# Layer 1 front end: gate logits folded into the query projection matmul, with the softplus steps rescheduled around it

A Trainium2 kernel in raw Bass, reviewed for correctness before it was run.

## The reference

~~~python
import numpy as np
import jax
import jax.numpy as jnp
def _softmax(x, axis=-1):
    return jax.nn.softmax(x, axis=axis)
def _gelu(x):
    return jax.nn.gelu(x, approximate=True)
def _silu(x):
    return jax.nn.silu(x)
def _sigmoid(x):
    return jax.nn.sigmoid(x)
def _layernorm(x, axis=-1, eps=1e-05):
    m = jnp.mean(x, axis=axis, keepdims=True)
    v = jnp.var(x, axis=axis, keepdims=True)
    return (x - m) / jnp.sqrt(v + eps)
def _scatter_add(tgt, idx, src, axis=0):
    return tgt.at[idx].add(src)
def _segment_sum(src, seg, n):
    return jax.ops.segment_sum(src, seg, n)
kernel_name = 'mk_prb_d2_jaxref_r8_b16a71'
def setup_inputs(seed: int=0):
    np.random.seed(seed)
    _w = jnp.asarray
    def _L0_attn_setup():
        import jax, jax.numpy as jnp
        import numpy as np
        EPS = 1.1920929e-07
        def _rms(x):
            return x * jax.lax.rsqrt(jnp.mean(x * x, axis=-1, keepdims=True) + EPS)
        key = jax.random.key(seed)
        k0, k1, k2, k3 = jax.random.split(key, 4)
        B, S, D, DFF = (4, 256, 256, 1024)
        x = jax.random.normal(k0, (B, S, D), dtype=jnp.float32)
        w_qkv = jax.random.normal(k1, (3 * D, D), dtype=jnp.float32) * 0.02
        w_swiglu = jax.random.normal(k2, (2 * DFF, D), dtype=jnp.float32) * 0.02
        w_out = jax.random.normal(k3, (D, DFF), dtype=jnp.float32) * 0.02
        return {'x': x, 'w_qkv': w_qkv, 'w_swiglu': w_swiglu, 'w_out': w_out}
    _L0_attn_in = _L0_attn_setup()
    def _L0_ffn_setup():
        import jax, jax.numpy as jnp
        import numpy as np
        B, S, H = (2, 256, 256)
        E, I = (32, 128)
        SI = 512
        K = 4
        G = 4
        TKG = 2
        SCALE = 2.5
        def _relu2(v):
            r = jax.nn.relu(v)
            return r * r
        key = jax.random.key(seed)
        ks = jax.random.split(key, 7)
        w = 0.02
        return {'x': jax.random.normal(ks[0], (B, S, H), jnp.float32), 'gate_w': jax.random.normal(ks[1], (H, E), jnp.float32) * w, 'e_bias': jax.random.normal(ks[2], (E,), jnp.float32) * 0.01, 'Wu': jax.random.normal(ks[3], (E, H, I), jnp.float32) * w, 'Wd': jax.random.normal(ks[4], (E, I, H), jnp.float32) * w, 'Wsu': jax.random.normal(ks[5], (H, SI), jnp.float32) * w, 'Wsd': jax.random.normal(ks[6], (SI, H), jnp.float32) * w}
    _L0_ffn_in = _L0_ffn_setup()
    def _L1_attn_setup():
        import jax, jax.numpy as jnp
        import numpy as np
        import math
        EPS = float(jnp.finfo(jnp.float32).eps)
        ROPE_BASE = 10000.0
        B, S, D_MODEL, H = (2, 256, 256, 16)
        D_K = D_MODEL // H
        def _rope_tables(seq_len, d_k, dtype):
            inv_freq = 1.0 / ROPE_BASE ** (jnp.arange(0, d_k, 2, dtype=dtype) / d_k)
            ang = jnp.arange(seq_len, dtype=dtype)[:, None] * inv_freq[None, :]
            cos = jnp.concatenate([jnp.cos(ang), jnp.cos(ang)], axis=-1)
            sin = jnp.concatenate([jnp.sin(ang), jnp.sin(ang)], axis=-1)
            return (cos, sin)
        def _rotate_half(x):
            half = x.shape[-1] // 2
            return jnp.concatenate([-x[..., half:], x[..., :half]], axis=-1)
        key = jax.random.key(seed)
        ks = jax.random.split(key, 5)
        scale = 1.0 / math.sqrt(D_MODEL)
        return {'X': jax.random.normal(ks[0], (B, S, D_MODEL), dtype=jnp.float32), 'Wq_w': jax.random.normal(ks[1], (D_MODEL, D_MODEL), dtype=jnp.float32) * scale, 'Wq_b': jax.random.normal(ks[2], (D_MODEL,), dtype=jnp.float32) * 0.01, 'Wo_w': jax.random.normal(ks[3], (D_MODEL, D_MODEL), dtype=jnp.float32) * scale, 'Wo_b': jax.random.normal(ks[4], (D_MODEL,), dtype=jnp.float32) * 0.01, 'rms_w': jnp.ones((D_MODEL,), dtype=jnp.float32)}
    _L1_attn_in = _L1_attn_setup()
    def _L1_ffn_setup():
        import jax, jax.numpy as jnp
        import numpy as np
        B, S, DIM = (2, 256, 256)
        INTER = 176
        E = 8
        K = 2
        SHARED = 1
        ROUTE_SCALE = 1.0
        def _expert(xt, w1, w2, w3, cw=None):
            h = jax.nn.silu((xt @ w1.T).astype(jnp.float32)) * (xt @ w3.T).astype(jnp.float32)
            if cw is not None:
                h = cw[:, None] * h
            return h.astype(xt.dtype) @ w2.T
        key = jax.random.key(seed)
        ks = jax.random.split(key, 9)
        bf = lambda k, shape: (jax.random.normal(k, shape, dtype=jnp.float32) * 0.02).astype(jnp.bfloat16)
        return {'x': jax.random.normal(ks[0], (B, S, DIM), dtype=jnp.float32).astype(jnp.bfloat16), 'gate_w': jax.random.normal(ks[1], (E, DIM), dtype=jnp.float32) * 0.02, 'gate_b': jax.random.normal(ks[2], (E,), dtype=jnp.float32) * 0.01, 'w1': bf(ks[3], (E, INTER, DIM)), 'w2': bf(ks[4], (E, DIM, INTER)), 'w3': bf(ks[5], (E, INTER, DIM)), 'sw1': bf(ks[6], (SHARED * INTER, DIM)), 'sw2': bf(ks[7], (DIM, SHARED * INTER)), 'sw3': bf(ks[8], (SHARED * INTER, DIM))}
    _L1_ffn_in = _L1_ffn_setup()
    _d = {'L0_attn_x': _L0_attn_in['x'], 'L0_attn_w_qkv': _L0_attn_in['w_qkv'], 'L0_attn_w_swiglu': _L0_attn_in['w_swiglu'], 'L0_attn_w_out': _L0_attn_in['w_out'], 'L0_ffn_gate_w': _L0_ffn_in['gate_w'], 'L0_ffn_e_bias': _L0_ffn_in['e_bias'], 'L0_ffn_Wu': _L0_ffn_in['Wu'], 'L0_ffn_Wd': _L0_ffn_in['Wd'], 'L0_ffn_Wsu': _L0_ffn_in['Wsu'], 'L0_ffn_Wsd': _L0_ffn_in['Wsd'], 'L1_attn_Wq_w': _L1_attn_in['Wq_w'], 'L1_attn_Wq_b': _L1_attn_in['Wq_b'], 'L1_attn_Wo_w': _L1_attn_in['Wo_w'], 'L1_attn_Wo_b': _L1_attn_in['Wo_b'], 'L1_attn_rms_w': _L1_attn_in['rms_w'], 'L1_ffn_gate_w': _L1_ffn_in['gate_w'], 'L1_ffn_gate_b': _L1_ffn_in['gate_b'], 'L1_ffn_w1': _L1_ffn_in['w1'], 'L1_ffn_w2': _L1_ffn_in['w2'], 'L1_ffn_w3': _L1_ffn_in['w3'], 'L1_ffn_sw1': _L1_ffn_in['sw1'], 'L1_ffn_sw2': _L1_ffn_in['sw2'], 'L1_ffn_sw3': _L1_ffn_in['sw3']}
    _x0 = _d['L0_attn_x']
    _d['L0_attn_x'] = jax.random.normal(jax.random.fold_in(jax.random.key(seed), 1), (16, 256, 256), dtype=_x0.dtype)
    del _x0
    return _d
def reference(L0_attn_x, L0_attn_w_qkv, L0_attn_w_swiglu, L0_attn_w_out, L0_ffn_gate_w, L0_ffn_e_bias, L0_ffn_Wu, L0_ffn_Wd, L0_ffn_Wsu, L0_ffn_Wsd, L1_attn_Wq_w, L1_attn_Wq_b, L1_attn_Wo_w, L1_attn_Wo_b, L1_attn_rms_w, L1_ffn_gate_w, L1_ffn_gate_b, L1_ffn_w1, L1_ffn_w2, L1_ffn_w3, L1_ffn_sw1, L1_ffn_sw2, L1_ffn_sw3):
    def _L0_attn_ref(x, w_qkv, w_swiglu, w_out):
        import jax, jax.numpy as jnp
        import numpy as np
        EPS = 1.1920929e-07
        def _rms(x):
            return x * jax.lax.rsqrt(jnp.mean(x * x, axis=-1, keepdims=True) + EPS)
        qkv = _rms(x) @ w_qkv.T
        q, k, v = jnp.split(qkv, 3, axis=-1)
        q = _rms(q)
        k = _rms(k)
        w = jnp.exp(k)
        kv_cum = jnp.cumsum(w * v, axis=1)
        w_cum = jnp.cumsum(w, axis=1)
        y = jax.nn.sigmoid(q) * (kv_cum / (w_cum + 1e-06))
        uv = y @ w_swiglu.T
        u, g = jnp.split(uv, 2, axis=-1)
        return x + u * jax.nn.silu(g) @ w_out.T
    def _L0_ffn_ref(x, gate_w, e_bias, Wu, Wd, Wsu, Wsd):
        import jax, jax.numpy as jnp
        import numpy as np
        B, S, H = (2, 256, 256)
        E, I = (32, 128)
        SI = 512
        K = 4
        G = 4
        TKG = 2
        SCALE = 2.5
        def _relu2(v):
            r = jax.nn.relu(v)
            return r * r
        orig_shape = x.shape
        h = x.reshape(-1, H)
        T = h.shape[0]
        logits = h @ gate_w
        scores = jax.nn.sigmoid(logits)
        sfc = scores + e_bias[None, :]
        per_group = sfc.reshape(T, G, E // G)
        group_scores = jnp.sum(jax.lax.top_k(per_group, 2)[0], axis=-1)
        _, gidx = jax.lax.top_k(group_scores, TKG)
        group_mask = jnp.sum(jax.nn.one_hot(gidx, G, dtype=sfc.dtype), axis=1)
        score_mask = jnp.repeat(group_mask, E // G, axis=-1)
        sfc_masked = jnp.where(score_mask > 0, sfc, 0.0)
        _, topk_idx = jax.lax.top_k(sfc_masked, K)
        topk_w = jnp.take_along_axis(scores, topk_idx, axis=1)
        topk_w = topk_w / (jnp.sum(topk_w, axis=-1, keepdims=True) + 1e-20)
        topk_w = topk_w * SCALE
        combine = jnp.zeros((T, E), scores.dtype).at[jnp.arange(T)[:, None], topk_idx].add(topk_w)
        up = jnp.einsum('th,ehi->tei', h, Wu)
        act = _relu2(up)
        routed = jnp.einsum('tei,te,eih->th', act, combine, Wd)
        shared = _relu2(h @ Wsu) @ Wsd
        out = (routed + shared).reshape(orig_shape)
        return out
    def _L1_attn_ref(X, Wq_w, Wq_b, Wo_w, Wo_b, rms_w):
        import jax, jax.numpy as jnp
        import numpy as np
        import math
        EPS = float(jnp.finfo(jnp.float32).eps)
        ROPE_BASE = 10000.0
        B, S, D_MODEL, H = (2, 256, 256, 16)
        D_K = D_MODEL // H
        def _rope_tables(seq_len, d_k, dtype):
            inv_freq = 1.0 / ROPE_BASE ** (jnp.arange(0, d_k, 2, dtype=dtype) / d_k)
            ang = jnp.arange(seq_len, dtype=dtype)[:, None] * inv_freq[None, :]
            cos = jnp.concatenate([jnp.cos(ang), jnp.cos(ang)], axis=-1)
            sin = jnp.concatenate([jnp.sin(ang), jnp.sin(ang)], axis=-1)
            return (cos, sin)
        def _rotate_half(x):
            half = x.shape[-1] // 2
            return jnp.concatenate([-x[..., half:], x[..., :half]], axis=-1)
        pre_X = X
        ms = jnp.mean(X * X, axis=-1, keepdims=True)
        Xn = X * jax.lax.rsqrt(ms + EPS) * rms_w
        b, s, _ = X.shape
        Q = (Xn @ Wq_w.T + Wq_b).reshape(b, s, H, D_K).transpose(0, 2, 1, 3)
        K = Q
        V = Q
        cos, sin = _rope_tables(s, D_K, X.dtype)
        Qr = Q * cos + _rotate_half(Q) * sin
        Kr = K * cos + _rotate_half(K) * sin
        A = jnp.einsum('bhqd,bhkd->bhqk', Qr, Kr) / math.sqrt(D_K)
        causal = jnp.tril(jnp.ones((s, s), dtype=bool))
        A = jnp.where(causal, A, -jnp.inf)
        A = jax.nn.softmax(A, axis=-1)
        O = jnp.einsum('bhqk,bhkd->bhqd', A, V)
        O = O.transpose(0, 2, 1, 3).reshape(b, s, H * D_K)
        O = O @ Wo_w.T + Wo_b
        return pre_X + O
    def _L1_ffn_ref(x, gate_w, gate_b, w1, w2, w3, sw1, sw2, sw3):
        import jax, jax.numpy as jnp
        import numpy as np
        B, S, DIM = (2, 256, 256)
        INTER = 176
        E = 8
        K = 2
        SHARED = 1
        ROUTE_SCALE = 1.0
        def _expert(xt, w1, w2, w3, cw=None):
            h = jax.nn.silu((xt @ w1.T).astype(jnp.float32)) * (xt @ w3.T).astype(jnp.float32)
            if cw is not None:
                h = cw[:, None] * h
            return h.astype(xt.dtype) @ w2.T
        Bx, Sx, D = x.shape
        xt = x.reshape(-1, D)
        T = xt.shape[0]
        scores = xt.astype(jnp.float32) @ gate_w.T
        scores = jnp.sqrt(jax.nn.softplus(scores))
        biased = scores + gate_b
        _, idx = jax.lax.top_k(biased, K)
        weights = jnp.take_along_axis(scores, idx, axis=1) * ROUTE_SCALE
        cw = jnp.einsum('tk,tke->te', weights, jax.nn.one_hot(idx, E, dtype=jnp.float32))
        y = jnp.zeros((T, D), dtype=xt.dtype)
        for e in range(E):
            y = y + _expert(xt, w1[e], w2[e], w3[e], cw[:, e])
        z = _expert(xt, sw1, sw2, sw3)
        return (y + z).reshape(Bx, Sx, D)
    x = L0_attn_x
    xn = _layernorm(x, axis=-1)
    x = x + _L0_attn_ref(xn, L0_attn_w_qkv, L0_attn_w_swiglu, L0_attn_w_out) + _L0_ffn_ref(xn, L0_ffn_gate_w, L0_ffn_e_bias, L0_ffn_Wu, L0_ffn_Wd, L0_ffn_Wsu, L0_ffn_Wsd)
    xn = _layernorm(x, axis=-1)
    x = x + _L1_attn_ref(xn, L1_attn_Wq_w, L1_attn_Wq_b, L1_attn_Wo_w, L1_attn_Wo_b, L1_attn_rms_w) + _L1_ffn_ref(xn, L1_ffn_gate_w, L1_ffn_gate_b, L1_ffn_w1, L1_ffn_w2, L1_ffn_w3, L1_ffn_sw1, L1_ffn_sw2, L1_ffn_sw3)
    return x
_drawn_inputs = setup_inputs
def setup_inputs(seed=0):
    import zlib
    import numpy as np
    out = dict(_drawn_inputs(seed))
    spreads = {'L1_attn_rms_w': (1.0, 0.6)}
    factors = {'L0_attn_w_qkv': 8.0,
     'L0_attn_w_swiglu': 8.0,
     'L0_attn_w_out': 8.0,
     'L0_ffn_gate_w': 3.318,
     'L0_ffn_e_bias': 7.972,
     'L0_ffn_Wu': 3.391,
     'L0_ffn_Wd': 3.107,
     'L1_attn_Wq_b': 129.28,
     'L1_attn_Wo_b': 164.271,
     'L1_ffn_gate_w': 200.0,
     'L1_ffn_gate_b': 200.0,
     'L0_ffn_Wsu': 7.936,
     'L0_ffn_Wsd': 7.186}
    for name, (base, spread) in spreads.items():
        noise = np.random.default_rng([zlib.crc32(name.encode()), seed]).standard_normal(out[name].shape)
        drawn = base * np.exp(spread * noise) if base else spread * noise
        out[name] = jnp.asarray(drawn.astype(out[name].dtype))
    for name, factor in factors.items():
        out[name] = (out[name] * factor).astype(out[name].dtype)
    return out
~~~

## The kernel before

This version passed the check below.

Parts that the change does not touch are left out, as marked.

~~~python
from contextlib import ExitStack
import concourse.bass as bass
from concourse import mybir
F32 = mybir.dt.float32
F32R = mybir.dt.float32r
BF16 = mybir.dt.bfloat16
I32 = mybir.dt.int32
U32 = mybir.dt.uint32
ALU = mybir.AluOpType
ACT = mybir.ActivationFunctionType
AX = mybir.AxisListType.X
P = 128
D = 256
KT = D // P
T = 4096
CH = 512
NCH = T // CH
TP = CH // P
NT = T // P
E0, TOP0, I0 = 32, 4, 128
G0 = 4
EG = E0 // G0
SCALE0 = 2.5
NB = (T * TOP0 + E0 * (P - 1)) // P + 1
SLOTS = NB * P
UG = 1024
SI = 512
# ... lines 28 to 32 left out
DK = D // H1
LN_EPS = 1e-5
RMS_EPS = 1.1920929e-07
class Shared:
    pass
class Chain:
    def __init__(self, eng, sem, per_round, done=None):
        self.eng, self.sem, self.per_round, self.done = eng, sem, per_round, done
        self.base, self.n = 0, 0
# ... lines 42 to 53 left out
def route_tokens(nc, k, st):
    sem, sb = k.sem, lambda name, shape, dt=F32: k.sb(st, name, shape, dt)
    E, K = E0, TOP0
# ... lines 57 to 100 left out
    with nc.Block() as block:
        @block.sync
        def _(sp):
# ... lines 104 to 107 left out
            for tile, name in consts:
                sp.dma_start(tile[:], k.io[name]).then_inc(k.consts_in, 16)
            sp.dma_start(gate_w[:], k.io["gate_w0"].rearrange("(f p) e -> p f e", p=P)).then_inc(w_in, 16)
            sp.dma_start(bias[:], k.io["bias0"]).then_inc(w_in, 16)
            sp.wait_ge(zeros_ok, 1)
# ... lines 113 to 141 left out
        def _(act):
            with act.Fori(0, NCH // 2) as i:
                for u in range(2):
# ... lines 145 to 150 left out
                    act.wait_ge(dve_own, k.DVE_A * c)
                    nc.scalar.activation(expn[:], logits[u][:, 0:TP * E], ACT.Exp, scale=-1.0).then_inc(exp_ok, 1)
        @block.tensor
        def _(pe):
# ... lines 155 to 180 left out
        def _(dve):
# ... lines 182 to 185 left out
            with nc.allow_low_precision("0 and 1 are exact in bf16"):
                v.memset(count[:], 0.0)
                v.memset(beats[:], 0.0)
                with dve.Fori(0, NCH // 2) as i:
                    for u in range(2):
# ... lines 191 to 198 left out
                        own.link(v.bn_aggr(mv[:, TP - 1], stats[:, TP - 1]))
                        v.tensor_scalar(var[:, u], mv[:, :, 1], LN_EPS, None, ALU.add).then_inc(var_ok, 1)
                        dve.wait_ge(rstd_ok, c + 1)
                        dve.wait_ge(xn_out[u], 16 * i)
                        dve.wait_ge(turned, KT * c)
                        for t in range(TP):
                            v.tensor_scalar(xn[:, u, t], x_t[:, u, t], mv[:, t, 0:1], rstd[:, u, t:t + 1],
                                            ALU.subtract, ALU.mult).then_inc(xn_ok, 1)
                        dve.wait_ge(exp_ok, c + 1)
                        own.link(v.tensor_scalar(biased[:].rearrange("p t e -> p (t e)"), expn[:], 1.0, None, ALU.add))
                        own.link(v.reciprocal(score[:], biased[:]))
# ... lines 210 to 275 left out
def mix_tokens(nc, k, st):
# ... lines 277 to 304 left out
    NS, SW = UG // P + SI // P, UG // P
# ... lines 306 to 322 left out
    QKV = {1: 0, 2: 1, 5: 2, 6: 3}
    CUM = {3: 0, 4: 1, 7: 2, 8: 3}
    ORDER = {1: 0, 2: 1, 3: 2, 4: 3, 5: 4, 6: 5, 7: 6, 8: 7, 10: 8}
# ... lines 326 to 332 left out
    with nc.Block() as block:
# ... lines 334 to 371 left out
        def _(pool):
# ... lines 373 to 376 left out
            def qkv(n, t, u):
                pool.wait_ge(qkm_ok, TP * n + t + 1)
                g.tensor_tensor(qk_pow[:], qk_mean[:], k.power[:, 0:2], ALU.pow).then_inc(qkp_ok, 1)
                pool.wait_ge(exp_ok, TP * n + t + 1)
                pool.sem_inc(stand, 1)
                g.tensor_scalar(eq[:, t], eq[:, t], 1.0, None, ALU.add).then_inc(eq1_ok, 1)
            def prologue():
                norm(0, 0, 0)
# ... lines 385 to 387 left out
            def body(c, i, u, more):
# ... lines 389 to 397 left out
                for s in range(NS):
# ... lines 399 to 401 left out
                    for _ in range(2):
                        if done < TP * TOP0:
                            t, j = divmod(done, TOP0)
                            g.indirect_dma_start(k.dram["xg"], bass.IndirectOffsetOnAxis(ap=slots[:, u, done:done + 1], axis=0),
                                                 xn[:, u, t], None).then_inc(scattered[u], 16)
                            done += 1
                assert done == TP * TOP0
            chunks(pool, body, prologue)
        @block.scalar
        def _(act):
# ... lines 412 to 418 left out
            def qkv(n, t):
# ... lines 420 to 425 left out
                a.activation(eq[:, t], prep_a[:, 0:D], ACT.Exp, scale=qk_scale[:, 0:1])
                a.activation(wv[:, t, D:2 * D], prep_a[:, D:2 * D], ACT.Exp, scale=qk_scale[:, 1:2]).then_inc(exp_ok, 1)
            def turn(n):
                act.wait_ge(prep_mm, 9 * n + 9)
# ... lines 430 to 451 left out
        def _(pe):
# ... lines 453 to 486 left out
            def up(c, u, s):
                pe.wait_ge(h_ok, NS * c + max(s - 1, 0))
                if s == 0:
                    pe.wait_ge(yT_ok, 2 * c + 2)
# ... lines 491 to 521 left out
        def _(dve):
# ... lines 523 to 534 left out
            def qkv(n, t, u):
# ... lines 536 to 539 left out
                v.tensor_tensor(qk_scale[:], qk_pow[:], rms_pm[:, u, t], ALU.mult).then_inc(scale_ok, 1)
                dve.wait_ge(exp_ok, TP * n + t + 1)
                v.scalar_tensor_tensor(wv[:, t, 0:D], prep_b[:, 0:D], rms[:, u, t:t + 1], wv[:, t, D:2 * D],
                                       ALU.mult, ALU.mult).then_inc(prep_read, 1)
# ... lines 544 to 559 left out
            def body(c, i, u, more):
                own_s.begin(c)
                for s in range(NS):
                    dve.wait_ge(gate_ok, NS * c + s + 1)
                    if s < SW:
                        own_s.link(v.scalar_tensor_tensor(gated[:, s % 2], gate[:, s % 2], 1.0, stream[s % 2][1][:], ALU.add, ALU.mult))
                        dve.wait_ge(down_ok, NS * c + max(s - 2, 0))
                        v.scalar_tensor_tensor(h[:, s % 3], gated[:, s % 2], 0.5, stream[s % 2][0][:], ALU.mult, ALU.mult).then_inc(h_ok, 1)
                    else:
# ... lines 569 to 583 left out
def expert_blocks(nc, k, st):
    sem, sb = k.sem, lambda name, shape, dt=F32: k.sb(st, name, shape, dt)
    AHEAD, RING = 6, 3
# ... lines 587 to 597 left out
    NQ = NB // 2
    STEPS = 6
    FIRST = 3
    LOOPS = (NQ - FIRST - AHEAD) // STEPS
# ... lines 602 to 743 left out
class Banks:
    def __init__(self, sem, tag, plan):
# ... lines 746 to 751 left out
        self.drained = [sem(f"{tag}_drained{b}") for b in range(8)]
    def fill(self, eng, name, c):
        bank, nth = self.at[name]
        eng.wait_ge(self.drained[bank], c * self.per_round[bank] + nth)
        return bank
    def full(self, ins, name):
        ins.then_inc(self.filled[self.at[name][0]], 1)
    def read(self, eng, name, c):
        bank, nth = self.at[name]
        eng.wait_ge(self.filled[bank], c * self.per_round[bank] + nth + 1)
        return bank
    def drain(self, ins, name):
        ins.then_inc(self.drained[self.at[name][0]], 1)
    def passed(self, eng, name, c):
        bank, nth = self.at[name]
        eng.wait_ge(self.drained[bank], c * self.per_round[bank] + nth + 1)
# ... lines 768 to 770 left out
def load_layer1(nc, k, pool):
# ... lines 772 to 778 left out
    for f in range(KT):
        for tile, name in ((k.w1, "w1"), (k.w3, "w3")):
            g.dma_start(tile[:, f, 0:ROWS1], k.io[name][f * P:(f + 1) * P]).then_inc(k.layer1_in, 16)
            n += 16
    full = ROWS1 // P
    g.dma_start(k.w2[:, 0:full], k.io["w2"][0:full * P].rearrange("(s p) d -> p s d", p=P)).then_inc(k.layer1_in, 16)
    g.dma_start(k.w2[0:ROWS1 - full * P, full], k.io["w2"][full * P:ROWS1]).then_inc(k.layer1_in, 16)
    assert n + 32 == k.NLAYER1
def layer1(nc, k, st):
    sem, sb = k.sem, lambda name, shape, dt=F32: k.sb(st, name, shape, dt)
    K = TOP0
    yk = sb("l_yk", [P, TP, K, D])
    x1 = sb("l_x1", [P, TP, D])
    xn = sb("l_xn", [P, TP, D])
    res = sb("l_res", [P, TP, D])
    slots = sb("l_slots", [P, TP * K], I32)
    w4 = sb("l_w4", [P, TP * K])
    stats = sb("l_stats", [P, TP, 6])
    mv = sb("l_mv", [P, TP, 2])
    var = sb("l_var", [P, TP])
    rstd = sb("l_rstd", [P, TP])
    ssx = sb("l_ssx", [P, TP])
    ms = sb("l_ms", [P, TP])
    rms = sb("l_rms", [P, TP])
    xh = sb("l_xh", [P, KT, CH], F32R)
    xl = sb("l_xl", [P, KT, CH], F32R)
    wqh, wql = sb("l_wqh", [P, KT, D], F32R), sb("l_wql", [P, KT, D], F32R)
    woh, wol = sb("l_woh", [P, KT, D], F32R), sb("l_wol", [P, KT, D], F32R)
    rms_w = sb("l_rms_w", [P, KT])
    bq, bo = sb("l_bq", [P, D]), sb("l_bo", [P, D])
    gate_w = sb("l_gate_w", [P, KT, E1])
    gwh, gwl = sb("l_gwh", [P, KT, E1], F32R), sb("l_gwl", [P, KT, E1], F32R)
    gate_b = sb("l_gate_b", [P, E1])
    root = sb("l_root", [P, TP * E1])
    absx, expx, wplus, lnw, zero, dif, score, biased = (sb(f"l_g{n}", [P, TP, E1]) for n in range(8))
    spos = sb("l_spos", [P, TP, E1])
    top8 = sb("l_top8", [P, TP, 8])
    index8 = sb("l_index8", [P, TP, 8], U32)
    chosen = sb("l_chosen", [P, TP, TOP1])
    onehot = sb("l_onehot", [P, TP, E1])
    onehot2 = sb("l_onehot2", [P, TP, E1])
    cw = sb("l_cw", [P, TP, E1])
    cwT = sb("l_cwT", [E1, CH])
    cb = sb("l_cb", [P, ROUTED1, CH])
    v_aug = sb("l_v", [P, TP, H1, DK + 1])
    cos, sin = sb("l_cos", [P, TP, DK]), sb("l_sin", [P, TP, DK])
    qr = sb("l_qr", [P, TP, H1, DK])
    rot = sb("l_rot", [P, TP, H1, DK])
    squares = rot[:].rearrange("p t h d -> p t (h d)")
    qa = sb("l_qa", [P, 2, H1, 64], F32R)
    kb = sb("l_kb", [P, 2, H1, 64], F32R)
    qaT = sb("l_qaT", [P, H1 // 2, S1], F32R)
    kbT = sb("l_kbT", [P, H1 // 2, S1], F32R)
    mx = sb("l_mx", [P, 2, 2, H1 // 2])
    pt0 = sb("l_pt0", [P, 2, 4, S1])
    wq = pt0[:, 0].rearrange("p (f a) n -> p f (a n)", f=KT)[:, :, 0:D]
    wo = pt0[:, 1].rearrange("p (f a) n -> p f (a n)", f=KT)[:, :, 0:D]
    pt1 = sb("l_pt1", [P, 2, 4, P])
# ... lines 837 to 843 left out
    SLOT = [ROUTED1 + n for n in range(SLOTS1 - ROUTED1)] + list(range(ROUTED1))
    WORK = [("ffn", 0), ("ffn", 1), ("split", 0)]
    turns = iter(range(2, SLOTS1))
    for b in range(2):
        WORK += [("sides", b)]
        if b == 0:
            WORK += [("weights", 0)]
        WORK += [("ffn", next(turns)), ("scores", b, 0), ("scores", b, 1)]
        if b == 1:
            WORK += [("turn_out", 0)]
        WORK += [("ffn", next(turns)), ("scores", b, 2), ("scores", b, 3), ("ffn", next(turns)), ("again", b)]
        WORK += [("ffn", next(turns)), ("probs", b, 0), ("probs", b, 1)]
        if b == 0:
            WORK += [("split", 1)]
        WORK += [("ffn", next(turns)), ("values", b, 0), ("probs", b, 2), ("probs", b, 3)]
        if b == 0:
            WORK += [("values", b, 1)]
    WORK += [("ffn", next(turns)), ("values", 1, 1), ("ffn", SLOTS1), ("turn_out", 1), ("ffn", SLOTS1 + 1)]
    assert next(turns, None) is None
    assert [w[1] for w in WORK if w[0] == "ffn"] == list(range(SLOTS1 + 2))
    GROUPS = [(g, kind, par, pp) for g in range(2) for kind, par, pp in
              [("two", 0, 0), ("two", 1, 0), ("two", 0, 1), ("two", 1, 1), ("four", 0, None), ("four", 1, None)]]
    SIDES = [(name, n) for n in range(4) for name in ("kb", "qa")]
    plan, turn = [], [0]
    def put(name):
        plan.append((name, 3 + turn[0] % 3))
        turn[0] += 1
    for f in range(KT):
        put(f"x{f}")
    put("logits")
    for t in range(TP):
        put(f"q{t}")
    for what, *at in WORK:
        if what == "ffn" and at[0] == 1:
            put("a1")
            put("b1")
        elif what == "ffn" and at[0] < SLOTS1:
            plan += [(f"a{at[0]}", 6), (f"b{at[0]}", 7)]
        if what == "weights":
            put("cw")
        if what == "sides":
            for name, n in SIDES:
                put(f"{name}{at[0]}{n}")
        if what == "scores":
            for n in range(3 * at[1], 3 * at[1] + 3):
                put(f"s{at[0]}{n}")
        if what == "again":
            for n in range(4):
                put(f"qm{at[0]}{n}")
        if what == "probs":
            for n in range(3 * at[1], 3 * at[1] + 3):
                put(f"p{at[0]}{n}")
        if what == "values":
            plan.append((f"o{at[0]}{at[1]}", 2))
        if what == "turn_out":
            put(f"oT{at[0]}")
    plan += [("acc0", 0), ("acc1", 1)]
    banks = Banks(sem, "l", plan)
# ... lines 902 to 904 left out
    ssx_ok, ms_ok, rms_ok, xh_ok = sem("l_ssx_ok"), sem("l_ms_ok"), sem("l_rms_ok"), sem("l_xh_ok")
    abs_ok, exp_ok, wplus_ok, ln_ok = sem("l_abs_ok"), sem("l_exp_ok"), sem("l_wplus_ok"), sem("l_ln_ok")
    sp_ok, score_ok, cw_ok = sem("l_sp_ok"), sem("l_score_ok"), sem("l_cw_ok")
    c_out, cb_in = sem("l_c_out"), [sem(f"l_cb_in{s}") for s in range(ROUTED1)]
# ... lines 909 to 916 left out
    ROWS = []
# ... lines 918 to 924 left out
    PARTS = [len([r for r in ROWS if r[0] == s]) for s in range(ROUTED1)]
    with nc.Block() as block:
# ... lines 927 to 955 left out
        def _(pool):
# ... lines 957 to 976 left out
            def body(c, more):
# ... lines 978 to 985 left out
                for n in range(1, SLOTS1 + 1):
# ... lines 987 to 991 left out
                    pool.wait_ge(hh_ok, SLOTS1 * c + s + 1)
                    pool.wait_ge(down_ok, (SLOTS1 - 1) * c + max(s - 1, 0))
                    g.tensor_tensor(hl[:, s % 2], hc[:, s % 2], hh[:, s % 2].bitcast(F32), ALU.subtract).then_inc(hl_ok, 1)
                    if more and n == SLOTS1 - 1:
                        std(c + 1)
# ... lines 997 to 1007 left out
        def _(act):
            a = nc.scalar
            act.wait_ge(consts, NCL)
            def squared(n):
# ... lines 1012 to 1016 left out
                ins.then_inc(ssx_ok, 1)
            def ffn(c, n):
                if 1 <= n <= SLOTS1:
                    s = n - 1
                    act.wait_ge(h_ok, SLOTS1 * c + s + 1)
                    act.wait_ge(down_ok, (SLOTS1 - 1) * c + max(s - 1, 0))
                    a.activation(hh[:, s % 2], hc[:, s % 2], ACT.Copy).then_inc(hh_ok, 1)
                if n < SLOTS1:
                    bank = banks.read(act, f"a{n}", c)
                    a.activation(gate[:, n % 2], k.ps[bank][:], ACT.Tanh, scale=0.5).then_inc(tanh_ok, 1)
            def split(c, b):
                act.wait_ge(rope_ok, c + 1)
                if b:
                    for n in range(1, 4):
                        banks.read(act, f"qm{b - 1}{n}", c)
                src = qr[:, 2 * b:2 * b + 2].rearrange("p t h d -> p (t h) d")
                kbv = kb[:].rearrange("p t h d -> p (t h) d")
                qav = qa[:].rearrange("p t h d -> p (t h) d")
                for dst, lo in ((kbv, 0), (kbv, DK), (qav, 0), (qav, 2 * DK)):
                    a.activation(dst[:, :, lo:lo + DK], src, ACT.Copy).then_inc(hi_ok, 1)
            def turned(c, name, tile, n):
                bank = banks.read(act, name, c)
                banks.drain(a.activation(tile[:, 2 * n:2 * n + 2].rearrange("p a n -> p (a n)"), k.ps[bank][:], ACT.Copy), name)
            def body(c, more):
                for f in range(KT):
                    bank = banks.read(act, f"x{f}", c)
                    a.activation(xh[:, f], k.ps[bank][:], ACT.Copy).then_inc(xh_ok, 1)
                banks.passed(act, "logits", c)
                a.activation(expx[:], absx[:], ACT.Exp, scale=-1.0).then_inc(exp_ok, 1)
                act.wait_ge(wplus_ok, c + 1)
                a.activation(lnw[:], wplus[:], ACT.Ln).then_inc(ln_ok, 1)
                for what, *at in WORK:
                    b = at[0]
                    if what == "ffn":
                        ffn(c, at[0])
                    if what == "weights":
                        bank = banks.read(act, "cw", c)
                        act.wait_ge(c_out, 16 * c)
                        banks.drain(a.activation(cwT[:], k.ps[bank][0:E1, :], ACT.Copy), "cw")
                    if what == "split":
                        split(c, b)
                    if what == "sides":
                        for n in range(4):
                            turned(c, f"kb{b}{n}", kbT, n)
                    if what == "again":
                        for n in (1, 3):
                            turned(c, f"qm{b}{n}", qaT, n)
                    if what == "probs":
                        for n in range(3 * at[1], 3 * at[1] + 3):
                            g, kind, par, pp = GROUPS[n]
                            bank = banks.read(act, f"p{b}{n}", c)
                            if n == 6:
                                banks.read(act, f"o{b}0", c)
                            dst = pt0[:, par, 2 * pp:2 * pp + 2] if kind == "two" else pt1[:, par]
                            banks.drain(a.activation(dst.rearrange("p a n -> p (a n)"), k.ps[bank][:], ACT.Exp, scale=DK ** -0.5), f"p{b}{n}")
                    if what == "turn_out":
                        bank = banks.read(act, f"oT{b}", c)
                        a.activation(oh[:, :, b * S1:(b + 1) * S1], k.ps[bank][:].rearrange("p (f n) -> p f n", f=KT), ACT.Copy).then_inc(oh_ok, 1)
                if more:
# ... lines 1076 to 1081 left out
        def _(pe):
            t_ = nc.tensor
            pe.wait_ge(consts, NCL)
            pe.wait_ge(prep_w, 4)
            def three(out, left, right, start, stop, **kw):
                parts = [(l, r, f) for l, r in ((0, 0), (1, 0), (0, 1)) for f in range(KT)]
                for n, (l, r, f) in enumerate(parts):
# ... lines 1089 to 1115 left out
            def values(c, b, g):
# ... lines 1117 to 1119 left out
                for a in range(4):
                    for par in range(2):
# ... lines 1122 to 1124 left out
                        t_.matmul(k.ps[bank][:, o[0]], pt0[:, par, a, 0:P], v0, start=True, stop=True)
                        t_.matmul(k.ps[bank][:, o[1]], pt0[:, par, a, P:S1], v0, start=True, stop=False)
                        m = t_.matmul(k.ps[bank][:, o[1]], pt1[:, par, a], v1, start=False, stop=True)
                banks.full(m, f"o{b}{g}")
            def up(c, n):
                s = SLOT[n]
                for name, w in (("a", k.w1), ("b", k.w3)):
                    bank = banks.fill(pe, f"{name}{n}", c)
                    parts = [(x, f) for x in (xh, xl) for f in range(KT)]
                    for i, (x, f) in enumerate(parts):
                        m = t_.matmul(k.ps[bank][:], w[:, f, s * P:(s + 1) * P], x[:, f], start=(i == 0), stop=(i == len(parts) - 1))
                    banks.full(m, f"{name}{n}")
            def down(c, n):
                if n == 0:
                    for i in range(2):
                        banks.fill(pe, f"acc{i}", c)
                pe.wait_ge(hh_ok, SLOTS1 * c + n + 1)
                pe.wait_ge(hl_ok, SLOTS1 * c + n + 1)
                for i, x in enumerate((hh, hl)):
                    for t in range(TP):
                        m = t_.matmul(k.ps[t // 2][:, (t % 2) * D:(t % 2 + 1) * D], x[:, n % 2, t * P:(t + 1) * P], k.w2[:, SLOT[n]],
                                      start=(n == 0 and i == 0 and t % 2 == 0), stop=False, skip_group_check=True)
                if n < SLOTS1 - 1:
                    m.then_inc(down_ok, 1)
            def body(c):
                pe.wait_ge(xn_ok, TP * c + TP)
                for f in range(KT):
                    bank = banks.fill(pe, f"x{f}", c)
                    for t in range(TP):
                        m = t_.transpose(k.ps[bank][:, t * P:(t + 1) * P], xn[:, t, f * P:(f + 1) * P], k.ident[:])
                    banks.full(m, f"x{f}")
                for f in range(KT):
                    banks.passed(pe, f"x{f}", c)
                bank = banks.fill(pe, "logits", c)
                for t in range(TP):
                    m = three(k.ps[bank][:, t * E1:(t + 1) * E1], lambda l, f: (xh, xl)[l][:, f, t * P:(t + 1) * P],
                              lambda r, f: (gwh, gwl)[r][:, f], True, True)
                banks.full(m, "logits")
                for t in range(TP):
                    bank = banks.fill(pe, f"q{t}", c)
                    m = three(k.ps[bank][:, 0:D], lambda l, f: (xh, xl)[l][:, f, t * P:(t + 1) * P],
                              lambda r, f: (wqh, wql)[r][:, f], True, True)
                    banks.full(m, f"q{t}")
                pe.wait_ge(k.layer1_in, k.NLAYER1)
                for what, *at in WORK:
                    b = at[0]
                    if what == "ffn":
                        n = at[0]
                        if n < SLOTS1:
                            up(c, n)
                        if n >= 2:
                            down(c, n - 2)
                    if what == "weights":
                        bank = banks.fill(pe, "cw", c)
                        pe.wait_ge(cw_ok, c + 1)
                        for t in range(TP):
                            m = t_.transpose(k.ps[bank][0:E1, t * P:(t + 1) * P], cw[:, t], k.ident[:])
                        banks.full(m, "cw")
                    if what == "sides":
                        pe.wait_ge(hi_ok, 4 * (2 * c + b) + 4)
                        pe.wait_ge(lo_ok, 2 * (2 * c + b) + 2)
                        for name, n in SIDES:
                            side(c, f"{name}{b}{n}", {"kb": kb, "qa": qa}[name], n)
                    if what == "scores":
                        if at[1] == 0:
                            for name, n in SIDES[-3:]:
                                banks.passed(pe, f"{name}{b}{n}", c)
                        for n in range(3 * at[1], 3 * at[1] + 3):
                            score_bank(c, f"s{b}{n}", n, 1, 3 * DK, qaT, kbT, mask1)
# ... lines 1194 to 1205 left out
                    if what == "turn_out":
                        bank = banks.fill(pe, f"oT{b}", c)
                        banks.passed(pe, f"o{b}1", c)
                        for f in range(KT):
                            for t in range(2):
                                m = t_.transpose(k.ps[bank][:, (f * 2 + t) * P:(f * 2 + t + 1) * P], on[:, t, f * P:(f + 1) * P], k.ident[:])
                        banks.full(m, f"oT{b}")
                for b in range(2):
                    banks.passed(pe, f"oT{b}", c)
                for t in range(TP):
                    m = three(k.ps[t // 2][:, (t % 2) * D:(t % 2 + 1) * D], lambda l, f: (oh, ol)[l][:, f, t * P:(t + 1) * P],
                              lambda r, f: (woh, wol)[r][:, f], False, True, skip_group_check=True)
                    if t % 2:
                        banks.full(m, f"acc{t // 2}")
            with pe.Fori(0, NCH) as c:
                body(c)
        @block.vector
        def _(dve):
            v = nc.vector
            own, own_f = Chain(dve, dve_own, k.DVE_L, stand), Chain(dve, dve_front, 7, stand)
            once = Chain(dve, dve_once, 0)
            dve.wait_ge(consts, NCL)
            v.memset(qa[:].bitcast(U32), 0)
            v.memset(v_aug[:], 1.0)
            once.link(v.memset(kb[:].bitcast(U32), 0))
            v.tensor_copy(kb[:, :, :, 3 * DK:3 * DK + 2], k.ones[:, 0:2 * H1 * 2].rearrange("p (t h a) -> p t h a", t=2, a=2))
            for f in range(KT):
                ins = v.tensor_scalar(wq[:, f], wq[:, f], rms_w[:, f:f + 1], None, ALU.mult)
            once.link(ins)
            v.tensor_copy(gwh[:], gate_w[:])
            v.tensor_copy(wqh[:], wq).then_inc(prep_w, 1)
            once.link(v.tensor_copy(woh[:], wo))
            dve.wait_ge(prep_w, 1)
            v.tensor_tensor(gwl[:], gate_w[:], gwh[:].bitcast(F32), ALU.subtract)
            v.tensor_tensor(wql[:], wq, wqh[:].bitcast(F32), ALU.subtract).then_inc(prep_w, 1)
            v.tensor_tensor(wol[:], wo, woh[:].bitcast(F32), ALU.subtract).then_inc(prep_w, 2)
            def combine(n, first):
                if first:
                    own_f.begin(n)
                    at = k.weight_of[:, bass.ds(n * TP * K, TP * K)] if not isinstance(n, int) else k.weight_of[:, n * TP * K:(n + 1) * TP * K]
                    own_f.link(v.tensor_copy(w4[:], at))
                    dve.wait_ge(r_in, 16 * n + 16)
                    dve.wait_ge(y_in, 16 * TP * K * (n + 1))
                for j in (0, 1) if first else (2, 3):
                    for t in range(TP):
                        i = t * K + j
                        ins = v.scalar_tensor_tensor(x1[:, t], yk[:, t, j], w4[:, i:i + 1], x1[:, t], ALU.mult, ALU.add)
                    own_f.link(ins)
                if first:
                    return
                dve.sem_inc(comb_ok, 1)
                for t in range(TP):
                    ins = v.bn_stats(stats[:, t], x1[:, t])
                own_f.link(ins, apart=True)
                for t in range(TP):
                    ins = v.bn_aggr(mv[:, t], stats[:, t])
                own_f.link(ins)
                v.tensor_scalar(var[:], mv[:, :, 1], LN_EPS, None, ALU.add).then_inc(var_ok, 1)
                own_f.end()
            def normed(n):
                dve.wait_ge(rstd_ok, n + 1)
                for t in range(TP):
                    v.tensor_scalar(xn[:, t], x1[:, t], mv[:, t, 0:1], rstd[:, t:t + 1], ALU.subtract, ALU.mult).then_inc(xn_ok, 1)
            def mean_square(n):
                dve.wait_ge(ssx_ok, n + 1)
                v.tensor_scalar(ms[:], ssx[:], 1.0 / D, RMS_EPS, ALU.mult, ALU.add).then_inc(ms_ok, 1)
            def choose_two(c):
# ... lines 1273 to 1285 left out
                v.tensor_tensor(cw[:], onehot[:], score[:], ALU.mult).then_inc(cw_ok, 1)
            def softplus(c):
                dve.wait_ge(wplus_ok, c + 1)
                own.link(v.tensor_scalar(dif[:], wplus[:], -1.0, None, ALU.add))
                own.link(v.tensor_scalar(zero[:], dif[:], 0.0, None, ALU.is_equal))
# ... lines 1291 to 1295 left out
                own.link(v.tensor_tensor(lnw[:], lnw[:], dif[:], ALU.mult))
                v.tensor_tensor(spos[:], spos[:], lnw[:], ALU.add).then_inc(sp_ok, 1)
            def rope():
                vq, half = v_aug[:, :, :, 0:DK], DK // 2
# ... lines 1300 to 1302 left out
                v.tensor_tensor(qr[:], qr[:], rot[:], ALU.add).then_inc(rope_ok, 1)
            def ffn(c, n):
                if 1 <= n <= SLOTS1:
                    weighted(c, n - 1)
                if n < SLOTS1:
                    dve.wait_ge(tanh_ok, SLOTS1 * c + n + 1)
                    bank = banks.read(dve, f"a{n}", c)
                    banks.drain(v.scalar_tensor_tensor(gated[:, n % 2], gate[:, n % 2], 1.0, k.ps[bank][:], ALU.add, ALU.mult), f"a{n}")
                    banks.passed(dve, f"a{n}", c)
                    dve.wait_ge(hh_ok, SLOTS1 * c + max(n - 1, 0))
                    dve.wait_ge(hl_ok, SLOTS1 * c + max(n - 1, 0))
                    bank = banks.read(dve, f"b{n}", c)
                    banks.drain(v.scalar_tensor_tensor(hc[:, n % 2], gated[:, n % 2], 0.5, k.ps[bank][:], ALU.mult, ALU.mult), f"b{n}")
            def weighted(c, n):
                banks.passed(dve, f"b{n}", c)
                if SLOT[n] < ROUTED1:
                    dve.wait_ge(cb_in[SLOT[n]], 16 * PARTS[SLOT[n]] * (c + 1))
                    v.tensor_tensor(hc[:, n % 2], hc[:, n % 2], cb[:, SLOT[n]], ALU.mult).then_inc(h_ok, 1)
                else:
                    dve.sem_inc(h_ok, 1)
            def turned(c, name, n):
                bank = banks.read(dve, name, c)
                banks.drain(v.tensor_copy(qaT[:, 2 * n:2 * n + 2].rearrange("p a n -> p (a n)"), k.ps[bank][:]), name)
            def max_rows(c, b):
                for n in (9, 10, 11):
                    banks.passed(dve, f"s{b}{n}", c)
                own.link(v.tensor_scalar(mx[:], mx[:], -1.0, None, ALU.mult))
                top = qa[:].rearrange("p t (q r) d -> p t r q d", r=2)
                for t in range(2):
                    ins = v.tensor_copy(top[:, t, :, :, 3 * DK], mx[:, t])
                own.link(ins)
                for t in range(2):
                    ins = v.tensor_tensor(top[:, t, :, :, 3 * DK + 1], mx[:, t], top[:, t, :, :, 3 * DK].bitcast(F32), ALU.subtract)
                ins.then_inc(mrow_ok, 1)
            def body(c, more):
                own.begin(c)
                for f in range(KT):
                    bank = banks.read(dve, f"x{f}", c)
                    dve.wait_ge(xh_ok, KT * c + f + 1)
                    banks.drain(v.tensor_tensor(xl[:, f], k.ps[bank][:], xh[:, f].bitcast(F32), ALU.subtract), f"x{f}")
                bank = banks.read(dve, "logits", c)
                logits = k.ps[bank][:, 0:TP * E1].rearrange("p (t e) -> p t e", e=E1)
                own.link(v.tensor_scalar(spos[:], logits, 0.0, None, ALU.max))
                banks.drain(v.scalar_tensor_tensor(absx[:], spos[:], 2.0, logits, ALU.mult, ALU.subtract), "logits")
                dve.wait_ge(rms_ok, c + 1)
                for t in range(TP):
                    if t == 1:
                        dve.wait_ge(exp_ok, c + 1)
                        v.tensor_scalar(wplus[:], expx[:], 1.0, None, ALU.add).then_inc(wplus_ok, 1)
                    if t == 2:
                        softplus(c)
                    bank = banks.read(dve, f"q{t}", c)
                    banks.drain(v.scalar_tensor_tensor(v_aug[:, t, :, 0:DK], k.ps[bank][:, 0:D].rearrange("p (h d) -> p h d", h=H1), rms[:, t:t + 1],
                                                       bq[:].rearrange("p (h d) -> p h d", h=H1), ALU.mult, ALU.add), f"q{t}")
                ffn(c, 0)
                for t in range(1, TP):
                    banks.passed(dve, f"q{t}", c)
                rope()
                for what, *at in WORK:
                    b = at[0]
                    if what == "ffn":
                        if at[0]:
                            ffn(c, at[0])
                        if at[0] == 1:
                            choose_two(c)
                        if more and at[0] in (SLOTS1 - 3, SLOTS1 - 2):
                            combine(c + 1, at[0] == SLOTS1 - 3)
                        if more and at[0] == SLOTS1 - 1:
                            normed(c + 1)
                    if what == "split":
                        dve.wait_ge(hi_ok, 4 * (2 * c + b) + 4)
                        q2 = qr[:, 2 * b:2 * b + 2].rearrange("p t h d -> p (t h) d")
                        kbv, qav = kb[:].rearrange("p t h d -> p (t h) d"), qa[:].rearrange("p t h d -> p (t h) d")
                        hi = kbv[:, :, 0:DK].bitcast(F32)
                        v.tensor_tensor(kbv[:, :, 2 * DK:3 * DK], q2, hi, ALU.subtract).then_inc(lo_ok, 1)
                        v.tensor_tensor(qav[:, :, DK:2 * DK], q2, hi, ALU.subtract).then_inc(lo_ok, 1)
                    if what == "sides":
                        for n in range(4):
                            turned(c, f"qa{b}{n}", n)
                    if what == "scores":
                        for n in range(3 * at[1], 3 * at[1] + 3):
                            g, kind, par, pp = GROUPS[n]
                            bank = banks.read(dve, f"s{b}{n}", c)
                            if kind == "two":
                                o, a = mx[:, 1, par, 4 * g + 2 * pp:4 * g + 2 * pp + 2], 2
                            else:
                                o, a = mx[:, 0, par, 4 * g:4 * g + 4], 4
                            banks.drain(v.tensor_reduce(o, k.ps[bank][:].rearrange("p (a n) -> p a n", a=a), AX, ALU.max), f"s{b}{n}")
                        if at[1] == 3:
                            max_rows(c, b)
# ... lines 1393 to 1422 left out
def program(nc, io, dram, out):
    with ExitStack() as top:
        def sem(name):
            return top.enter_context(nc.semaphore(name))
        def sb(stack, name, shape, dt=F32):
            return stack.enter_context(nc.sbuf_tensor(name, shape, dt))
        k = Shared()
        k.io, k.dram, k.out, k.sem, k.sb = io, dram, out, sem, sb
        k.ps = [top.enter_context(nc.psum_tensor(f"bank{i}", [P, 512], F32)) for i in range(8)]
# ... lines 1432 to 1488 left out
def scratch(nc, kind="Internal"):
    def d(name, *shape):
        return nc.dram_tensor("s_" + name, shape, F32, kind=kind).ap()
# ... lines 1492 to 1522 left out
def kernel(**inputs):
# ... lines 1524 to 1528 left out
    io = {name: nc.dram_tensor("in_" + name, v.shape, mybir.dt.from_np(v.dtype), kind="ExternalInput").ap()
          for name, v in arrays.items()}
    out = nc.dram_tensor("out", (T, D), F32, kind="ExternalOutput").ap()
# ... lines 1532 to 1535 left out
~~~

## The change

The router's gate weights become eight extra columns of the split query weights `wqh` and `wql`, so one group of F32R matmuls per token tile yields both the query projection and the gate logits. This removes the separate `logits` PSUM bank turn and its narrow eight-column matmuls. The Vector engine copies the logits of each tile to SBUF while it drains the `q` banks. It then runs the softplus steps after the drains, interleaved with the first FFN slot and with RoPE, and `abs_ok` replaces the bank semaphore as the signal to the Scalar engine.

~~~diff
--- before.py
+++ after.py
@@ -801,14 +801,14 @@
     ms = sb("l_ms", [P, TP])
     rms = sb("l_rms", [P, TP])
     xh = sb("l_xh", [P, KT, CH], F32R)
     xl = sb("l_xl", [P, KT, CH], F32R)
-    wqh, wql = sb("l_wqh", [P, KT, D], F32R), sb("l_wql", [P, KT, D], F32R)
+    wqh, wql = sb("l_wqh", [P, KT, D + E1], F32R), sb("l_wql", [P, KT, D + E1], F32R)
     woh, wol = sb("l_woh", [P, KT, D], F32R), sb("l_wol", [P, KT, D], F32R)
     rms_w = sb("l_rms_w", [P, KT])
     bq, bo = sb("l_bq", [P, D]), sb("l_bo", [P, D])
     gate_w = sb("l_gate_w", [P, KT, E1])
-    gwh, gwl = sb("l_gwh", [P, KT, E1], F32R), sb("l_gwl", [P, KT, E1], F32R)
+    logits = sb("l_logits", [P, TP, E1])
     gate_b = sb("l_gate_b", [P, E1])
     root = sb("l_root", [P, TP * E1])
     absx, expx, wplus, lnw, zero, dif, score, biased = (sb(f"l_g{n}", [P, TP, E1]) for n in range(8))
     spos = sb("l_spos", [P, TP, E1])
@@ -869,9 +869,8 @@
         plan.append((name, 3 + turn[0] % 3))
         turn[0] += 1
     for f in range(KT):
         put(f"x{f}")
-    put("logits")
     for t in range(TP):
         put(f"q{t}")
     for what, *at in WORK:
         if what == "ffn" and at[0] == 1:
@@ -1040,9 +1039,9 @@
             def body(c, more):
                 for f in range(KT):
                     bank = banks.read(act, f"x{f}", c)
                     a.activation(xh[:, f], k.ps[bank][:], ACT.Copy).then_inc(xh_ok, 1)
-                banks.passed(act, "logits", c)
+                act.wait_ge(abs_ok, c + 1)
                 a.activation(expx[:], absx[:], ACT.Exp, scale=-1.0).then_inc(exp_ok, 1)
                 act.wait_ge(wplus_ok, c + 1)
                 a.activation(lnw[:], wplus[:], ACT.Ln).then_inc(ln_ok, 1)
                 for what, *at in WORK:
@@ -1154,16 +1153,11 @@
                         m = t_.transpose(k.ps[bank][:, t * P:(t + 1) * P], xn[:, t, f * P:(f + 1) * P], k.ident[:])
                     banks.full(m, f"x{f}")
                 for f in range(KT):
                     banks.passed(pe, f"x{f}", c)
-                bank = banks.fill(pe, "logits", c)
-                for t in range(TP):
-                    m = three(k.ps[bank][:, t * E1:(t + 1) * E1], lambda l, f: (xh, xl)[l][:, f, t * P:(t + 1) * P],
-                              lambda r, f: (gwh, gwl)[r][:, f], True, True)
-                banks.full(m, "logits")
                 for t in range(TP):
                     bank = banks.fill(pe, f"q{t}", c)
-                    m = three(k.ps[bank][:, 0:D], lambda l, f: (xh, xl)[l][:, f, t * P:(t + 1) * P],
+                    m = three(k.ps[bank][:, 0:D + E1], lambda l, f: (xh, xl)[l][:, f, t * P:(t + 1) * P],
                               lambda r, f: (wqh, wql)[r][:, f], True, True)
                     banks.full(m, f"q{t}")
                 pe.wait_ge(k.layer1_in, k.NLAYER1)
                 for what, *at in WORK:
@@ -1231,14 +1225,14 @@
             v.tensor_copy(kb[:, :, :, 3 * DK:3 * DK + 2], k.ones[:, 0:2 * H1 * 2].rearrange("p (t h a) -> p t h a", t=2, a=2))
             for f in range(KT):
                 ins = v.tensor_scalar(wq[:, f], wq[:, f], rms_w[:, f:f + 1], None, ALU.mult)
             once.link(ins)
-            v.tensor_copy(gwh[:], gate_w[:])
-            v.tensor_copy(wqh[:], wq).then_inc(prep_w, 1)
+            v.tensor_copy(wqh[:, :, D:], gate_w[:])
+            v.tensor_copy(wqh[:, :, 0:D], wq).then_inc(prep_w, 1)
             once.link(v.tensor_copy(woh[:], wo))
             dve.wait_ge(prep_w, 1)
-            v.tensor_tensor(gwl[:], gate_w[:], gwh[:].bitcast(F32), ALU.subtract)
-            v.tensor_tensor(wql[:], wq, wqh[:].bitcast(F32), ALU.subtract).then_inc(prep_w, 1)
+            v.tensor_tensor(wql[:, :, D:], gate_w[:], wqh[:, :, D:].bitcast(F32), ALU.subtract)
+            v.tensor_tensor(wql[:, :, 0:D], wq, wqh[:, :, 0:D].bitcast(F32), ALU.subtract).then_inc(prep_w, 1)
             v.tensor_tensor(wol[:], wo, woh[:].bitcast(F32), ALU.subtract).then_inc(prep_w, 2)
             def combine(n, first):
                 if first:
                     own_f.begin(n)
@@ -1339,26 +1333,23 @@
                 for f in range(KT):
                     bank = banks.read(dve, f"x{f}", c)
                     dve.wait_ge(xh_ok, KT * c + f + 1)
                     banks.drain(v.tensor_tensor(xl[:, f], k.ps[bank][:], xh[:, f].bitcast(F32), ALU.subtract), f"x{f}")
-                bank = banks.read(dve, "logits", c)
-                logits = k.ps[bank][:, 0:TP * E1].rearrange("p (t e) -> p t e", e=E1)
-                own.link(v.tensor_scalar(spos[:], logits, 0.0, None, ALU.max))
-                banks.drain(v.scalar_tensor_tensor(absx[:], spos[:], 2.0, logits, ALU.mult, ALU.subtract), "logits")
                 dve.wait_ge(rms_ok, c + 1)
                 for t in range(TP):
-                    if t == 1:
-                        dve.wait_ge(exp_ok, c + 1)
-                        v.tensor_scalar(wplus[:], expx[:], 1.0, None, ALU.add).then_inc(wplus_ok, 1)
-                    if t == 2:
-                        softplus(c)
                     bank = banks.read(dve, f"q{t}", c)
+                    v.tensor_copy(logits[:, t], k.ps[bank][:, D:D + E1])
                     banks.drain(v.scalar_tensor_tensor(v_aug[:, t, :, 0:DK], k.ps[bank][:, 0:D].rearrange("p (h d) -> p h d", h=H1), rms[:, t:t + 1],
                                                        bq[:].rearrange("p (h d) -> p h d", h=H1), ALU.mult, ALU.add), f"q{t}")
-                ffn(c, 0)
                 for t in range(1, TP):
                     banks.passed(dve, f"q{t}", c)
+                own.link(v.tensor_scalar(spos[:], logits[:], 0.0, None, ALU.max))
+                v.scalar_tensor_tensor(absx[:], spos[:], 2.0, logits[:], ALU.mult, ALU.subtract).then_inc(abs_ok, 1)
+                ffn(c, 0)
+                dve.wait_ge(exp_ok, c + 1)
+                v.tensor_scalar(wplus[:], expx[:], 1.0, None, ALU.add).then_inc(wplus_ok, 1)
                 rope()
+                softplus(c)
                 for what, *at in WORK:
                     b = at[0]
                     if what == "ffn":
                         if at[0]:
~~~

## The check

The check is the build for the chip, then a run in the instruction-level simulator with its race detector on. The run must end, and the outputs must be finite and agree with the reference within bounds. The ways it can end:

A. it passes
B. a data race: two accesses to the same memory (SBUF, PSUM or DRAM) that nothing orders, a PSUM bank conflict among them
C. a semaphore race: a wait that different increments can meet, or an increment or clear that is not ordered with a wait and can change what the wait sees
D. deadlock or hang: instructions wait on each other for ever, whether the build finds the cycle, the simulator stops, or the run times out
E. NaN or inf turns up in an output or on the way
F. wrong values: finite, but they differ from the reference by more than the check allows
G. a read of memory that was never written or still holds another tile's data, or an access out of bounds
H. the build refuses the kernel: no space, an operand or instruction that the hardware rules do not allow, or a check of the builder such as low-precision accumulation
I. the chip stops the program with an error

## The review, before the run

**Order across engines in the front of `body` (least trusted).** The softplus chain goes back and forth between DVE and ACT, and the change moves DVE's half of it.

ACT's body is unchanged apart from one wait. It copies `xh` and waits `abs_ok >= c + 1`, then runs Exp (`exp_ok`). Next comes `act.wait_ge(wplus_ok, c + 1)`, then Ln, and only then the `WORK` loop. The first item there is `("ffn", 0)`, whose Tanh on bank `a0` does `.then_inc(tanh_ok, 1)`.

DVE's new order is: the `xl` drains, `rms_ok`, the four `q` drains, spos, absx (`abs_ok`), `ffn(c, 0)`, `dve.wait_ge(exp_ok, c + 1)`, then wplus (`wplus_ok`), rope and softplus.

For `n = 0`, `ffn` begins with `dve.wait_ge(tanh_ok, SLOTS1 * c + n + 1)`. With real numbers at `c = 0`:
- DVE raises `abs_ok` to 1, then stops at `tanh_ok >= 1`.
- ACT passes `abs_ok >= 1`, runs Exp so that `exp_ok` is 1, then stops at `wplus_ok >= 1`.
- The only `wplus_ok` increment shown is on DVE, behind `ffn(c, 0)`.
- The only `tanh_ok` increment shown is on ACT, behind the `wplus_ok` wait.

Each engine's stream runs in order, so neither wait can be met. In the old code wplus was issued at `t == 1` and softplus at `t == 2`, both ahead of `ffn(c, 0)`, so ACT reached its Tanh. ACT's `WORK` loop does not skip slot 0, and no earlier Tanh is issued for it. PE can finish `a0` and `b0` into banks 6 and 7, but that frees nobody.

**Bank plan.** Without `put("logits")` the turns are x0→3, x1→4, q0→5, q1→3, q2→4, q3→5. Counts come from the plan, and `fill` waits for the previous drain of the bank. The sets of three, such as `SIDES[-3:]` and `q1..q3`, still cover all three rotating banks. Safe.

**PSUM width.** `k.ps[bank][:, 0:D + E1]` is 264 fp32, or 1056 bytes, inside one 2 KiB bank. The Trainium skill's PSUM page allows 512 fp32 per matmul output. Safe.

**Drain of `q`.** `v.tensor_copy(logits[:, t], ...)` precedes the `scalar_tensor_tensor` that carries the drain on the same engine, so the bank is not released early. The `passed` waits on q1 to q3 come before `spos` reads `logits`, and q3 shares a bank with q0. Safe.

**Weight preparation.** Both halves of `wqh` are written before the first `prep_w` increment. Both halves of `wql` are written before the second. The total is still 1 + 1 + 2 = 4, matching `pe.wait_ge(prep_w, 4)`. Shapes are `[P, KT, E1]` and `[P, KT, D]` on both sides. Safe.

**Chains.** One `own.link` on spos is kept and the softplus links only move, so the count against `k.DVE_L` is unchanged.

**`abs_ok`.** It was already declared. It now has one increment and one wait value per chunk.

**`rms_ok` before the logits.** `sp_ok` already came after `rms_ok`, so Pool gains no new cycle here.

**Numerics.** The gate columns are not multiplied by `rms_w` or by `rms`, as the reference asks. Only columns `0:D` take those scales. The three-part F32R split is the same as before.

**Space.** The two weight tiles grow by 64 bytes each, `logits` takes 128, and `gwh` and `gwl` give back 128. The net is 128 bytes per partition, and the margin cannot be seen.

Chances: A 2%, B 1%, C 1%, D 92%, E 0.5%, F 1%, G 0.5%, H 2%, I 0%.

Forecast: D.

## The result

The version deadlocked.

~~~text
DeadlockException: Deadlock detected!
simulate(): machine quiescent with 7 timeline(s) still parked — deadlock:
  core 0 I-4947: parked on SemWait { wait: SyncWait { sync_type: semaphore, id: 208, ant_name: Some("l_sp_ok"), wait_mode: sem_ge_reg, wait_value: None, wait_reg: Some("Pool_tmp_4942") }, receive_overhead_ns: 35 }
  core 0 I-5179: parked on SemWait { wait: SyncWait { sync_type: semaphore, id: 206, ant_name: Some("l_wplus_ok"), wait_mode: sem_ge_reg, wait_value: None, wait_reg: Some("Activation_tmp_5174") }, receive_overhead_ns: 8 }
  core 0 I-7894: parked on SemWait { wait: SyncWait { sync_type: semaphore, id: 187, ant_name: Some("l_drained4"), wait_mode: sem_ge_reg, wait_value: None, wait_reg: Some("SP_tmp_4755") }, receive_overhead_ns: 0 }
  core 0 I-7906: parked on DeviceAcquire { device: Engine { engine: Pool, component: WAIT_STAGE }, role: OTHER, parts: DeviceParts { mask: 65535, mode: 0 } }
  core 0 I-7909: parked on DeviceAcquire { device: Engine { engine: Activation, component: WAIT_STAGE }, role: OTHER, parts: DeviceParts { mask: 65535, mode: 0 } }
  core 0 I-7916: parked on SemWait { wait: SyncWait { sync_type: semaphore, id: 224, ant_name: Some("l_hi_ok"), wait_mode: sem_ge_reg, wait_value: None, wait_reg: Some("PE_tmp_5735") }, receive_overhead_ns: 12 }
  core 0 I-7925: parked on SemWait { wait: SyncWait { sync_type: semaphore, id: 230, ant_name: Some("l_tanh_ok"), wait_mode: sem_ge_reg, wait_value: None, wait_reg: Some("DVE_tmp_6796") }, receive_overhead_ns: 11 }
  Core 0: DVE waits for ACT, ACT waits for DVE.
  The program has branches, so an instruction said to be still to come may never run.
  Core 0: DVE is stuck at I-7925 (FusedRegOps, just before kernel.py:1304): l_tanh_ok (Sem230) is 0 and must be >= 1. ACT I-5185 (Activation, kernel.py:1025) would add 1, but comes 3 instructions after I-5179, where ACT is stuck; 25 more instructions would add to it.
  Core 0: ACT is stuck at I-5179 (Activation, kernel.py:1046): l_wplus_ok (Sem206) is 0 and must be >= 1. DVE I-6811 (TensorScalarPtr, kernel.py:1349) would add 1, but comes 5 instructions after I-7925, where DVE is stuck; 1 more instruction would add to it.
  Core 0: PL is stuck at I-4947 (TensorTensor, kernel.py:982): l_sp_ok (Sem208) is 0 and must be >= 1. DVE I-6849 (TensorTensor, kernel.py:1291) would add 1, but comes 26 instructions after I-7925, where DVE is stuck; 1 more instruction would add to it.
[cut]
~~~

## The repair

A later version passed the same check. Against the failing version:

~~~diff
--- before.py
+++ after.py
@@ -1338,23 +1338,23 @@
                 for t in range(TP):
                     bank = banks.read(dve, f"q{t}", c)
                     v.tensor_copy(logits[:, t], k.ps[bank][:, D:D + E1])
                     banks.drain(v.scalar_tensor_tensor(v_aug[:, t, :, 0:DK], k.ps[bank][:, 0:D].rearrange("p (h d) -> p h d", h=H1), rms[:, t:t + 1],
                                                        bq[:].rearrange("p (h d) -> p h d", h=H1), ALU.mult, ALU.add), f"q{t}")
                 for t in range(1, TP):
                     banks.passed(dve, f"q{t}", c)
                 own.link(v.tensor_scalar(spos[:], logits[:], 0.0, None, ALU.max))
                 v.scalar_tensor_tensor(absx[:], spos[:], 2.0, logits[:], ALU.mult, ALU.subtract).then_inc(abs_ok, 1)
-                ffn(c, 0)
                 dve.wait_ge(exp_ok, c + 1)
                 v.tensor_scalar(wplus[:], expx[:], 1.0, None, ALU.add).then_inc(wplus_ok, 1)
                 rope()
                 softplus(c)
+                ffn(c, 0)
                 for what, *at in WORK:
                     b = at[0]
                     if what == "ffn":
                         if at[0]:
                             ffn(c, at[0])
                         if at[0] == 1:
                             choose_two(c)
                         if more and at[0] in (SLOTS1 - 3, SLOTS1 - 2):
                             combine(c + 1, at[0] == SLOTS1 - 3)
~~~

## Which parts matter

Each of these was run through the same check:

- only the part of the repair at lines 1347 to 1347 (from `ffn(c, 0)`) of the failing version: deadlocked, as before
- only the part of the repair at lines 1352 to 1352 (from `for what, *at in WORK:`) of the failing version: deadlocked, as before

## Why

The change moved the later part of the Vector engine's half of the softplus exchange, from `wplus` on, to the wrong side of `ffn(c, 0)`. The exchange goes back and forth between the Vector and Scalar engines, and the first FFN slot is a second exchange between the same two. The Scalar engine's order of the two did not change.

**Vector order in the failing version**
1. `absx`, which raises `abs_ok`.
2. `ffn(c, 0)`, which opens with `dve.wait_ge(tanh_ok, SLOTS1 * c + n + 1)`.
3. `dve.wait_ge(exp_ok, c + 1)`.
4. `v.tensor_scalar(wplus[:], expx[:], 1.0, None, ALU.add).then_inc(wplus_ok, 1)`.

**Scalar order**
1. The wait on `abs_ok`, then Exp.
2. `act.wait_ge(wplus_ok, c + 1)`, then Ln.
3. The `WORK` loop, whose first item is `("ffn", 0)`. Its Tanh carries `.then_inc(tanh_ok, 1)`.

At `c = 0` the Vector engine needs `tanh_ok` at 0 + 0 + 1 = 1, and the Scalar engine needs `wplus_ok` at 1. The Tanh follows the Scalar engine's `wplus_ok` wait, and the `wplus` instruction follows the Vector engine's `tanh_ok` wait. Neither is reached. In the version before the change, `wplus` was issued at `t == 1`, ahead of `ffn(c, 0)`, so no cycle existed.

The tool reports this pair. DVE is stuck at I-7925 because `l_tanh_ok (Sem230) is 0 and must be >= 1`, and the increment at I-5185 comes 3 instructions after the place where ACT is stuck. ACT is stuck at I-5179 on `l_wplus_ok`, and the increment at I-6811 comes 5 instructions after I-7925. Thresholds of 1 with both values at 0 place the stop in the first trip.

The other semaphore waits are not members of this pair. Pool waits for `l_sp_ok`, whose increment lies 26 instructions past the stuck DVE wait. PE waits for `l_hi_ok`, which the Scalar engine raises in `split`, a later `WORK` item. The SP wait on `l_drained4` is in lines left out. Two further timelines, of Pool and Activation, are parked on their engine's wait stage.

**The repair** moves one call, `ffn(c, 0)`, from before the `exp_ok` wait to after `softplus(c)`. The `wplus` increment now precedes the `tanh_ok` wait, so the Scalar engine can run Ln and then Tanh. This cures the order. No wait is weakened.

Both halves of the move are needed, as the partial runs show:
- **Insertion alone** leaves the first `ffn(c, 0)` in place, and with it the same cycle.
- **Deletion alone** leaves slot 0 never run by the Vector engine, because the `WORK` loop skips it with `if at[0]:`. By the code, `ffn(c, 1)` then calls `weighted(c, 0)`, which waits in `banks.passed(dve, f"b{n}", c)` for a drain of `b0` that nothing issues. That run deadlocked too. Its message is not printed, so this route is read from the code.

The folded gate columns, the wider `wqh` and `wql`, the `logits` copies, the new bank plan and `abs_ok` all stay in the version that passes, so they are not the fault.

Putting `wplus` ahead of `ffn(c, 0)` is what breaks this cycle. Whether the call could stand directly after the `wplus` line, before `rope()` and `softplus(c)`, was not run.

## On a chip

Yes: the kernel would hang in the first chunk, because both waits sit in the engines' own streams and no other statement shown raises `tanh_ok` or `wplus_ok`. This rests on the code and on the Trainium skill's page "Debugging Trainium Hangs", which gives unsatisfiable semaphore waits as a cause of hangs at the kernel level. No run on a chip is shown.

## The review in hindsight

The review was right, and it named the two waits of the cycle that the tool reports. The deciding step was to write out both engines' orders and put numbers to them at `c = 0`: DVE "stops at `tanh_ok >= 1`" and ACT "stops at `wplus_ok >= 1`". It then checked for a way out of the cycle: the `WORK` loop does not skip slot 0 on the Scalar engine, and no earlier Tanh is issued for that slot in the code shown.

Its findings on the bank plan, the PSUM width, the drain order of the `q` banks and the weight preparation agree with the repaired version, which keeps all of those parts and passed. No real flaw stands out.

## What to carry to other kernels

When one engine's instructions are reordered, list the order of waits and increments on every engine it exchanges signals with. For each wait, find the increment that meets it and check that nothing ahead of that increment depends on an increment behind the wait. Two exchanges between the same pair of engines must come in a compatible order on both sides. When such a call is moved as a repair, the deletion and the insertion belong together: here each alone still deadlocked.
